# A change to a kernel

A Trainium2 kernel in Tile for eight cores. Each change is traced through the code before it is run; then its result is given, and at the end why.

## The inputs

From the reference program:

~~~python
kernel_name = 'mk_conv_preact_d2_conv_nchw256_c8e142'
~~~

The reference program's inputs, by name, type and shape, before any split over the cores:

~~~text
x: bfloat16 [8, 256, 96, 96]
L0_conv_w1: bfloat16 [256, 256]
L0_conv_b1: bfloat16 [256]
L0_conv_w2: bfloat16 [256, 256]
L0_conv_b2: bfloat16 [256]
L0_conv_w3: bfloat16 [256, 256]
L0_conv_b3: bfloat16 [256]
L0_conv_w_out: bfloat16 [256, 256]
L0_conv_temperature: bfloat16 [8, 1, 1]
L1_conv_Wq: bfloat16 [32, 256]
L1_conv_bq: bfloat16 [32]
L1_conv_Wk: bfloat16 [32, 256]
L1_conv_bk: bfloat16 [32]
L1_conv_Wv: bfloat16 [256, 256]
L1_conv_bv: bfloat16 [256]
~~~

## The kernel

This version passes the check below. Parts that the changes do not touch are left out, as marked.

~~~python
import math
import concourse.bass as bass
from concourse import mybir
from concourse.libnrt import PhysicalAddress, get_dma_mask_from_physical, logical_to_physical_core_id
from concourse.masks import make_block_diagonal, make_identity
AF = mybir.ActivationFunctionType
OP = mybir.AluOpType
AX = mybir.AxisListType
BF = mybir.dt.bfloat16
F32 = mybir.dt.float32
ET = mybir.EngineType
B, C, H, W = 8, 256, 96, 96
N = H * W
NC = 8
NS = N // NC
NT = NS // 128
NH = 3
TW = NS // NH
GN = 8 * N
RW = H // NC
BW = 1024 + 8
XW = 2 * RW * RW + 2 * RW
ZB = 2
LAND = 3
LAG = 7.0
QUEUE = 4
EARLY = 2
PI = math.pi
RANK = {"gath": -10000}
for kinds, rank in (
    ("hT hC hM hE hX xh", -160),
    ("c cT rs tb tab", 180),
    ("u s a", -70),
    ("z", -690),
    ("y x1", -550),
    ("ss sm sta", -160),
    ("xp xt", -45),
    ("gp var std nm Ws bp bqk kp h k", -380),
    ("kx kxm kxa", -430),
    ("kr kg ap at qn qp qT", 210),
    ("f o", -130),
    ("cred", -2000),
    ("done", 670),
):
    RANK.update((k, rank) for k in kinds.split())
GROUPS = [list(range(8))]
SYNC = mybir.DependencyInfo(mybir.DependencyClass.Sync, mybir.DependencyReason.DATA)
class Plan:
    def __init__(self, rings):
        self.size = dict(rings)
        self.ops = []
    def op(self, engine, us, fn, need=(), out=None, take=None, free=(), also=(), lag=0.2, table=None):
        takes = list(also) + ([(take, out)] if take else [])
        self.ops.append(dict(engine=engine, us=us, fn=fn, pri=100 * out[1] + RANK[out[0]], need=list(need), out=out, takes=takes, free=list(free), lag=lag, table=table))
    def emit(self):
        todo = sorted(range(len(self.ops)), key=lambda i: (self.ops[i]["pri"], i))
        at, idle, table, taken, gone = {}, {}, None, {r: [] for r in self.size}, {}
        now = 0.0
        def open_(ring, n):
            t, size = taken[ring], self.size[ring]
            return all(gone.get(t[j], 1e9) <= now for j in range(max(len(t) - size, 0), len(t) + n - size))
        while todo:
            picked = None
            for i in todo:
                o = self.ops[i]
                if idle.get(o["engine"], 0.0) > now or any(at.get(k, 1e9) > now for k in o["need"]):
                    continue
                rings = [r for r, _ in o["takes"]]
                if not all(open_(r, rings.count(r)) for r in set(rings)):
                    continue
                picked = i
                break
            if picked is None:
                now = min(t for t in (*idle.values(), *at.values(), *gone.values()) if t > now)
                continue
            o = self.ops[picked]
            todo.remove(picked)
            us = o["us"]
            if o["table"]:
                us += 1.28 if table != o["table"] else 0.0
                table = o["table"]
            for r, k in o["takes"]:
                taken[r].append(k)
            idle[o["engine"]] = now + us
            at[o["out"]] = now + us + o["lag"]
            for k in o["free"]:
                gone[k] = now + us + 0.1
            o["fn"]()
        self.length = now
def input_shard_spec():
    return {}
def kernel(tc, ins, outs):
# ... lines 93 to 95 left out
    PE, ACT, DVE, POOL, SP = nc.tensor, nc.scalar, nc.vector, nc.gpsimd, nc.sync
    pid_s = nc.sync.partition_id()
    pid_a = nc.scalar.partition_id()
    pid_v = nc.vector.partition_id()
    def bc(ap, shape):
        return ap.to_broadcast(shape)
    const = tc.sbuf_pool(name="const", bufs=1)
    with const as cp:
        bvr = cp.tile([1, 256], BF, name="bvr")
        xs = cp.tile([128, B, 2, NS], BF, name="xs")
        xh = cp.tile([128, B, 8, XW], BF, name="xh")
        gath = cp.tile([128, 8, BW], BF, name="gath")
        def rowsums(snd, f, ct, g):
            dst = snd[:, :, 288 + ct * RW + g:288 + ct * RW + g + 4]
            a, c = (bc(t.rearrange("p (u h) -> p u h", u=1), [128, 8, 4]) for t in (f[:, :, H], pre[:, g:g + 4]))
            DVE.tensor_tensor(dst, a, c, OP.mult)
        def shift(b, ps, cc, sem):
            def turn(g):
                p = ps([128, 4, 256], BF)
                for i in range(4):
                    for ct in range(2):
                        PE.transpose(p[:H, i, ct * 128:(ct + 1) * 128], in_=xs[:, b, ct, (g + i) * W:(g + i + 1) * W], identity=ident[:])
                xT = cp.tile([H, 4, 256], BF, name="xT", tag="xT", bufs=2)
                for i in (0, 2):
                    ACT.copy(xT[:, i:i + 2], p[:H, i:i + 2])
                return xT
            snd = cp.tile([128, 8, XW], BF, name="snd", tag="snd", bufs=2)
# ... lines 123 to 134 left out
            inc = cc.remote_dma_broadcast_einops(xh[:, b], snd[:], remote_sem=sem, rearrange="R p S f -> S p R f")
            cc.wait_inc(sem, inc, acquire=[xh[:, b]])
            yield
        psA = tc.psum_pool(name="psA", bufs=1)
        sbA = tc.sbuf_pool(name="sbA", bufs=1)
        pa = psA.__enter__()
        sa = sbA.__enter__()
        rows = sa.tile([1, 3 * 256 + 64 + 8], BF, name="rows")
        WO = sa.tile([128, 2, 256], BF, name="WO")
        WV = sa.tile([128, 2, 256], BF, name="WV")
        W1 = sa.tile([128, 2, 256], BF, name="W1")
        W2 = sa.tile([128, 2, 256], BF, name="W2")
        W3 = sa.tile([128, 2, 256], BF, name="W3")
        WQ = sa.tile([32, 256], BF, name="WQ")
        WK = sa.tile([32, 256], BF, name="WK")
        sbX = tc.sbuf_pool(name="sbX", bufs=1)
        sx_ = sbX.__enter__()
        X = sx_.tile([128, 2, H, W], BF, name="X")
# ... lines 153 to 156 left out
        def ld(r, eng):
            src = xb if eng is SP else xb2
            for j in range(2):
                eng.dma_start(out=X[:, j, r[0]:r[1], :], in_=src[:, j, r[0]:r[1], :])
        ld(lo[0], SP)
        ld(hi[0], ACT)
        for nm, t in (("L0_conv_w1", W1), ("L0_conv_w2", W2), ("L0_conv_w3", W3)):
# ... lines 164 to 166 left out
        for nm in ("L0_conv_b1", "L0_conv_b2", "L0_conv_b3", "L1_conv_bq", "L1_conv_bk"):
# ... lines 168 to 187 left out
        ident = cp.tile([128, 128], BF, name="ident")
        make_identity(nc, ident[:])
        nident = cp.tile([128, 128], BF, name="nident")
        DVE.tensor_scalar(nident[:], ident[:], -1.0, None, OP.mult)
        identf = sa.tile([128, 128], F32, name="identf")
        DVE.tensor_copy(identf[:], ident[:])
        ones = cp.tile([128, 128], BF, name="ones")
        DVE.memset(ones[:], 1.0)
        onesf = cp.tile([1, 1], F32, name="onesf")
        DVE.memset(onesf[:], 1.0)
        def tp(shape, dt=F32):
            return pa.tile(shape, dt, tag="tp", bufs=4, name="tp")
        W12T = sa.tile([128, 2, 512], BF, name="W12T")
        WOT = cp.tile([128, 2, 256], BF, name="WOT")
        WVT = cp.tile([128, 2, 256], BF, name="WVT")
        WQKT = cp.tile([128, 2, 64], BF, name="WQKT")
        def wtrans(src, dst, o0):
            p = tp([128, 2, 256], BF)
            for k in range(2):
                for m in range(2):
                    PE.transpose(p[:, k, m * 128:(m + 1) * 128], in_=src[:, m, k * 128:(k + 1) * 128], identity=ident[:])
            ACT.copy(dst[:, :, o0:o0 + 256], p[:])
        psG = tc.psum_pool(name="psG", bufs=1)
        pg = psG.__enter__()
        G = [pg.tile([128, 512], F32, name=f"G{i}", tag=f"G{i}") for i in range(4)]
        NEO = 4
        EOs = [sx_.tile([128, 2, 2, 258], BF, name=f"EO{i}") for i in range(NEO)]
        for t in EOs:
            POOL.memset(t[:, :, :, 256:258], 1.0)
        ez = sx_.tile([128, 2, 2, W], BF, name="ez")
        oz = sx_.tile([128, 2, 2, W], BF, name="oz")
        EH = sx_.tile([128, 2, 2, 258], BF, name="EH")
        chunks = [(i, min(i + 6, 48)) for i in range(1, 48, 6)]
        views = {}
        def evenodd(ck):
            if ck < len(chunks):
                h0, h1 = chunks[ck]
                nh = h1 - h0
                e = sx_.tile([128, 2, 6, W], BF, name="e", tag="e", bufs=2)
# ... lines 227 to 245 left out
        def turn2(i):
# ... lines 247 to 253 left out
            EO = EOs[i % NEO]
# ... lines 255 to 261 left out
        def gram(i):
            ck, two, _ = work[i]
            EO = lt = EOs[i % NEO]
# ... lines 265 to 267 left out
            for q, (_, n) in enumerate(two):
                st, last = i == 0 and q == 0, i + 1 == len(work) and q + 1 == len(two)
                l, r = lt[:, q], EO[:, q]
                PE.matmul(G[0][:, 0:257], lhsT=l[:n, 0, 0:128], rhs=r[:n, 0, 0:257], start=st, stop=last)
                PE.matmul(G[1][:, 0:129], lhsT=l[:n, 0, 128:256], rhs=r[:n, 0, 128:257], start=st, stop=last)
                PE.matmul(G[2][:, 0:256], lhsT=l[:n, 1, 0:128], rhs=r[:n, 1, 0:256], start=st, stop=last)
                PE.matmul(G[3][:, 0:128], lhsT=l[:n, 1, 128:256], rhs=r[:n, 1, 128:256], start=st, stop=last)
        with tc.manual_schedule(engines={ET.PE, ET.Activation, ET.DVE}):
            evenodd(0)
            evenodd(1)
            AHEAD = 2
# ... lines 279 to 281 left out
                    if work[i][2]:
                        evenodd(work[i][0] + 2)
                if i >= AHEAD:
                    gram(i - AHEAD)
        sbX.__exit__(None, None, None)
        wtrans(W1, W12T, 0)
        wtrans(W2, W12T, 256)
        g8 = cp.tile([128, 128], F32, name="g8")
        make_block_diagonal(nc, g8[:], 8)
        bd32 = cp.tile([128, 128], F32, name="bd32")
        make_block_diagonal(nc, bd32[:], 32)
        def itile(pool_, shape, name, pattern, base, mul, mask=None):
            ti = sa.tile(shape, mybir.dt.int32, name=name + "i")
            POOL.iota(ti[:], pattern=pattern, base=base, channel_multiplier=mul)
            if mask:
                DVE.tensor_scalar(ti[:], ti[:], mask, None, OP.bitwise_and)
            t = pool_.tile(shape, F32, name=name)
            DVE.tensor_copy(t[:], ti[:])
            return t
# ... lines 301 to 305 left out
        e0 = sa.tile([128, 128], F32, name="e0")
        DVE.tensor_scalar(e0[:], cyc[:], 0.0, 1.0 / 32, OP.is_equal, OP.mult)
        DVE.tensor_tensor(e0[:], e0[:], bd32[:], OP.mult)
        ang = sa.tile([128, 2, 128], F32, name="ang")
        pi_ = sa.tile([128, 128], mybir.dt.int32, name="pi_")
# ... lines 311 to 319 left out
        FC = sa.tile([128, 2, 128], BF, name="FC")
        DVE.scalar_tensor_tensor(FC[:], ang[:], 1.0 / 32, bc(bd32[:].rearrange("p (u d) -> p u d", u=1), [128, 2, 128]), OP.mult, OP.mult)
        sc_h = sa.tile([128, 2, H], F32, name="sc_h")
        scr = sa.tile([128, 2, H], F32, name="scr")
# ... lines 324 to 326 left out
        SEL = cp.tile([8, 4, 3, 8, 4], BF, name="SEL")
        sel = sa.tile([8, 4, H], BF, name="sel")
        r4i = sa.tile([8, 1], mybir.dt.int32, name="r4i")
        POOL.iota(r4i[:], pattern=[[1, 1]], base=0, channel_multiplier=1)
        DVE.tensor_scalar(r4i[:], r4i[:], 3, None, OP.bitwise_and)
        r4f = sa.tile([8, 5], F32, name="r4f")
# ... lines 333 to 335 left out
        selt = sa.tile([8, H], F32, name="selt")
# ... lines 337 to 340 left out
        hown = sa.tile([128, RW], F32, name="hown")
        DVE.tensor_copy(hown[:], hcol[:, bass.ds(pid_v * RW, RW)])
        DVE.tensor_scalar(hown[:], hown[:], 1e-3, None, OP.max)
        pre = cp.tile([128, RW], F32, name="pre")
        ACT.activation(pre[:], hown[:], AF.Sin, scale=PI / 96)
        DVE.tensor_scalar(pre[:], pre[:], 1.0 / 96, None, OP.mult)
        hp = sa.tile([RW, 1], F32, name="hp")
        DVE.tensor_copy(hp[:], hrow[:, bass.ds(pid_v * RW, 1)])
        DVE.tensor_scalar(hp[:], hp[:], 1e-3, None, OP.max)
        prp = sa.tile([RW, 1], F32, name="prp")
        ACT.activation(prp[:], hp[:], AF.Sin, scale=PI / 96)
        th = sa.tile([RW, 2, 2 * H - 1], F32, name="th")
# ... lines 353 to 358 left out
        tr = sa.tile([RW, 2 * H], BF, name="tr")
# ... lines 360 to 363 left out
        CT = cp.tile([H, RW, H + 1], BF, name="CT")
# ... lines 365 to 367 left out
        cols = cp.tile([128, 8], F32, name="cols")
        one1 = ones[0:1, 0:1]
        def col(dst, row_ap):
            PE.matmul(dst, lhsT=row_ap, rhs=one1, start=True, stop=True)
        rrow = sa.tile([1, 2, 4, 32], BF, name="rrow")
# ... lines 373 to 379 left out
        for i, nm in enumerate(("L1_conv_bq", "L1_conv_bk")):
            PE.matmul(cols_p[:, 320 + 32 * i:352 + 32 * i], lhsT=ones[0:1, :], rhs=rows[0:1, off[nm]:off[nm] + 32], start=True, stop=True)
        for ct in range(2):
# ... lines 383 to 386 left out
        b3c = sa.tile([128, 2], BF, name="b3c")
        DVE.tensor_copy(b3c[:], cols_p[:, 2:4])
        bqkb = cp.tile([128, 64], F32, name="bqkb")
        DVE.tensor_copy(bqkb[:], cols_p[:, 320:384])
        b2b = sa.tile([128, 64], F32, name="b2b")
        DVE.tensor_copy(b2b[:], cols_p[:, 64:128])
        st = sa.tile([128, 4], F32, name="st")
        junk = sa.tile([128, 128], F32, name="junk")
        dg = sa.tile([128, 4], F32, name="dg")
# ... lines 396 to 404 left out
        ur = sa.tile([1, 2, 256], F32, name="ur")
# ... lines 406 to 411 left out
        mom = sa.tile([128, 4], F32, name="mom")
        DVE.tensor_scalar(mom[:], gs[:, 0:4], 1.0 / GN, None, OP.mult)
        var = sa.tile([128, 2], F32, name="var")
# ... lines 415 to 418 left out
        s1 = sa.tile([128, 2], F32, name="s1")
        DVE.reciprocal(s1[:], var[:])
        dm = sa.tile([128, 2], F32, name="dm")
        DVE.scalar_tensor_tensor(dm[:], st[:, 0:2], 1.0 / N, mom[:, 0:2], OP.mult, OP.subtract)
        dmb = sa.tile([128, 2], BF, name="dmb")
        DVE.tensor_copy(dmb[:], dm[:])
        nm = sa.tile([128, 2, 2], BF, name="nm")
        DVE.tensor_scalar(nm[:, :, 0], mom[:, 0:2], -1.0, None, OP.mult)
        DVE.scalar_tensor_tensor(nm[:, :, 1], mom[:, 0:2], -1.0, nm[:, :, 0], OP.mult, OP.subtract)
        WsT = sa.tile([128, 2, 512], BF, name="WsT")
        for j in range(2):
            DVE.tensor_scalar(WsT[:, j], W12T[:, j], s1[:, j:j + 1], None, OP.mult)
        Qs = sa.tile([128, 384], F32, name="Qs")
        ACT.copy(Qs[:, 0:256], G[2][:, 0:256])
        ACT.copy(Qs[:, 256:384], G[3][:, 0:128])
        SR = sa.tile([128, 2, 2, 256], BF, name="SR")
# ... lines 435 to 444 left out
        prod = sa.tile([128, 2, 512], BF, name="prod")
# ... lines 446 to 454 left out
        T = sa.tile([128, 2, 256], BF, name="T")
        ACT.copy(T[:].rearrange("p a b -> p (a b)"), tp_[:])
        bp = tp([128, 512])
        for ct in range(2):
# ... lines 459 to 461 left out
        for ct, p0, cs, c0 in heads:
            for k in range(2):
                PE.matmul(bp[p0:p0 + 32, 256 + cs.start:256 + cs.stop], lhsT=bc(dmb[:, k:k + 1], [128, 32]), rhs=WsT[:, k, c0:c0 + 32], start=k == 0, stop=k == 1)
        be1 = sa.tile([128, 2], F32, name="be1")
        DVE.tensor_tensor(be1[:], bp[:, 0:2], cols[:, 0:2], OP.add)
        be2 = sa.tile([128, 64], F32, name="be2")
        DVE.tensor_tensor(be2[:], bp[:, 256:320], b2b[:], OP.add)
        nbe1 = sa.tile([128, 2], F32, name="nbe1")
        DVE.tensor_scalar(nbe1[:], be1[:], 2.0 * N, None, OP.mult)
        npp = tp([128, 512])
        for ct in range(2):
            for k in range(2):
                PE.matmul(npp[:, ct:ct + 1], lhsT=prod[:, k, ct * 128:(ct + 1) * 128], rhs=ones[:, 0:1], start=k == 0, stop=k == 1)
        for ct, p0, cs, c0 in heads:
            for k in range(2):
                PE.matmul(npp[p0:p0 + 32, 256 + cs.start:256 + cs.stop], lhsT=ones[:, 0:32], rhs=prod[:, k, c0:c0 + 32], start=k == 0, stop=k == 1)
        nq = sa.tile([128, 2], F32, name="nq")
# ... lines 479 to 481 left out
        nk = sa.tile([128, 64], F32, name="nk")
# ... lines 483 to 494 left out
        L = sa.tile([128, 2, 32], F32, name="L")
        mx = sa.tile([128, 2], F32, name="mx")
        sm = sa.tile([128, 2], F32, name="sm")
        A = sa.tile([128, 2, 128], BF, name="A")
        for ct, p0, cs, c0 in heads:
            for k in range(2):
                PE.matmul(qk[p0:p0 + 32, cs], lhsT=WsT[:, k, c0 - 256:c0 - 224], rhs=T[:, k, c0 - 256:c0 - 224], start=k == 0, stop=k == 1)
        for ct in range(2):
# ... lines 503 to 506 left out
        for ct in range(2):
# ... lines 508 to 510 left out
        for ct in range(2):
            DVE.scalar_tensor_tensor(A[:, ct].rearrange("p (u d) -> p u d", u=4), bc(L[:, ct:ct + 1], [128, 4, 32]), sm[:, ct:ct + 1], bd4, OP.mult, OP.mult)
        GT = sa.tile([128, 2, 2, 128], BF, name="GT")
        gp = tp([128, 2, 2, 128])
        for ct in range(2):
# ... lines 516 to 518 left out
        mine = sa.tile([128, BW], BF, name="mine")
        mineM = mine[:, 0:1024].rearrange("p (k m) -> p k m", k=2)
        cf = sa.tile([128, 4], F32, name="cf")
# ... lines 522 to 527 left out
        for q in range(4):
            sl = slice(q * 128, (q + 1) * 128)
            PE.matmul(c1p[:, q:q + 1], lhsT=GT[:, q // 2, q % 2], rhs=b3c[:, q // 2:q // 2 + 1], start=True, stop=False)
            for k in range(2):
                for z in range(2):
                    PE.matmul(c1p[:, q:q + 1], lhsT=mineM[:, k, sl], rhs=nm[:, k, z:z + 1], start=False, stop=k == 1 and z == 1)
        DVE.tensor_copy(cf[:], c1p[:, 0:4])
        DVE.tensor_copy(mine[:, 1024:1028], cf[:])
        DVE.tensor_tensor(mine[:, 1028:1032], cf[:], mine[:, 1024:1028], OP.subtract)
        with tc.collective(replica_groups=GROUPS, shared_outs=[gath[:]], sems=1) as cc:
            inc = cc.remote_dma_broadcast_einops(gath[:], mine[:], remote_sem=cc.sems[0], repeat="R p f -> S p R f")
            cc.wait_inc(cc.sems[0], inc, acquire=[gath[:]])
        wtrans(WO, WOT, 0)
        wtrans(WV, WVT, 0)
# ... lines 542 to 546 left out
        with tc.collective(replica_groups=GROUPS, shared_outs=[xh[:]], sems=EARLY, stream="x") as ccx:
            for b in range(EARLY):
                for _ in shift(b, lambda sh, dt: pS.tile(sh, dt, tag="sh", bufs=4, name="sh"), ccx, ccx.sems[b]):
                    pass
        psS.__exit__(None, None, None)
        psA.__exit__(None, None, None)
        sbA.__exit__(None, None, None)
        with tc.sbuf_pool(name="sbB", bufs=1) as sb, tc.psum_pool(name="psB", bufs=1) as pb:
            def sml(shape, dt=F32):
                return pb.tile(shape, dt, tag="ps", bufs=8, name="ps")
            def t_(name, shape, dt, bufs=2):
                return sb.tile(shape, dt, name=name, tag=name, bufs=bufs)
            stas = [sb.tile([128, 8, 4], F32, name=f"sta{i}") for i in range(4)]
            kxas = [sb.tile([128, 8, 128], BF, name=f"kxa{i}") for i in range(2)]
            lands = [sb.tile([128, 7, NS], BF, name=f"land{i}") for i in range(LAND)]
            shared = [t[:] for t in (*stas, *kxas, *lands, xh)]
            plan = Plan({"sml": 8, "t": 2, "z": ZB, "x1T": 2, "snd": 2, "xT": 2, "tab": 2, "rs": 2, "h": 1, "kxa": 2})
            op = plan.op
            op("NET", 6.0, lambda: None, out=("gath", 0))
            stores = []
            def store(dst, src):
                i = SP.dma_start(out=dst, in_=src, cond=(pid_s == 0)).ins
                if len(stores) >= QUEUE:
                    tc.add_manual_dep(i, stores[-QUEUE].name, SYNC, reason="short queue")
                stores.append(i)
            def shift_ops(b):
                d = {}
                def turn(g):
                    def pe():
                        d["p", g] = p = sml([128, 4, 256], BF)
                        d["xT", g] = cp.tile([H, 4, 256], BF, name="xT", tag="xT", bufs=2)
                        for i in range(4):
                            for ct in range(2):
                                PE.transpose(p[:H, i, ct * 128:(ct + 1) * 128], in_=xs[:, b, ct, (g + i) * W:(g + i + 1) * W], identity=ident[:])
                    def dve():
                        DVE.tensor_copy(d["xT", g][:], d["p", g][:H])
                    op("PE", 0.54, pe, out=("hT", b, g), take="sml", also=[("xT", ("hC", b, g))])
                    op("DVE", 0.6, dve, need=[("hT", b, g)], out=("hC", b, g), free=[("hT", b, g)])
                def mul(g, ct):
                    def pe():
                        if g == 0 and ct == 0:
                            d["snd"] = cp.tile([128, 8, XW], BF, name="snd", tag="snd", bufs=2)
                        d["f", g, ct] = f = sml([128, 4, 128])
                        for i in range(4):
                            PE.matmul(f[:, i, 0:H + 1], lhsT=d["xT", g][:, i, ct * 128:(ct + 1) * 128], rhs=CT[:, g + i], start=True, stop=True)
                    def act():
                        f = d["f", g, ct]
                        dst = d["snd"][:, :, ct * 144:(ct + 1) * 144].rearrange("p s (m h) -> p s m h", h=RW)[:, :, :, g:g + 4]
                        ACT.copy(dst.rearrange("p s m h -> p h s m"), f[:, :, H - 1::-1].rearrange("p h (s m) -> p h s m", s=8))
                    def dve():
                        rowsums(d["snd"], d["f", g, ct], ct, g)
                    op("PE", 0.21, pe, need=[("hC", b, g)], out=("hM", b, g, ct), take="sml", free=[("hC", b, g)] if ct else [],
                       also=[("snd", ("hS", b))] if g == 0 and ct == 0 else [])
                    op("ACT", 0.37, act, need=[("hM", b, g, ct)], out=("hE", b, g, ct))
                    op("DVE", 0.07, dve, need=[("hM", b, g, ct), ("hE", b, g, ct)], out=("hX", b, g, ct), free=[("hM", b, g, ct)])
                def send():
                    sem = cc.sems[4 * B + b]
                    inc = cc.remote_dma_broadcast_einops(xh[:, b], d["snd"][:], remote_sem=sem, rearrange="R p S f -> S p R f")
                    cc.wait_inc(sem, inc, acquire=[xh[:, b]])
                for g in range(0, RW, 4):
                    turn(g)
                for g in range(0, RW, 4):
                    for ct in range(2):
                        mul(g, ct)
                op("POOL", 0.5, send, need=[("hX", b, g, ct) for g in range(0, RW, 4) for ct in range(2)], out=("xh", b), lag=8.0, free=[("hS", b)])
            def sum_ops(b):
                d = {}
                gM = gath[:, b, 0:1024].rearrange("p (k m) -> p k m", k=2)
                x1 = xs[:, b]
                have = [("gath", 0)] + ([("xh", b)] if b >= EARLY else [])
                def c_pe():
                    d["cTp"] = sml([8, 128], BF)
                    PE.transpose(d["cTp"][:], in_=gath[:, b, 1024:1032], identity=ident[:])
                def c_dve():
                    d["cT"] = t_("cT", [8, 128], BF)
                    DVE.tensor_copy(d["cT"][:], d["cTp"][:])
                def sums_act():
                    d["rs"] = rs = t_("rs", [128, 2, 3, 8, 4], BF)
                    for k in range(2):
                        ACT.copy(rs[:, k], xh[:, b, :, 288 + RW * k:288 + RW * (k + 1)].rearrange("p r (j h) -> p j r h", j=3))
                def tab_pe():
                    d["tbp"] = tbp = sml([H, 4, 128])
                    for k in range(2):
                        PE.matmul(tbp[:].rearrange("p q c -> p (q c)"), lhsT=d["rs"][:, k].rearrange("p j r h -> p (j r h)"), rhs=gM[:, k], start=k == 0, stop=k == 1)
                    for q in range(4):
                        PE.matmul(tbp[:, q], lhsT=SEL[:, q].rearrange("p j r h -> p (j r h)"), rhs=d["cT"][:], start=False, stop=True, skip_group_check=True)
                def tab_dve():
                    d["tab"] = t_("tab", [H, 4, 128], BF)
                    DVE.tensor_copy(d["tab"][:], d["tbp"][:])
                op("PE", 0.1, c_pe, need=have, out=("c", b), take="sml", also=[("tab", ("tab", b))])
                op("DVE", 0.13, c_dve, need=[("c", b)], out=("cT", b), free=[("c", b)])
                op("ACT", 0.25, sums_act, need=have[1:], out=("rs", b), take="rs")
                op("PE", 0.8, tab_pe, need=[("cT", b), ("rs", b)], out=("tb", b), take="sml", free=[("rs", b)])
                op("DVE", 0.6, tab_dve, need=[("tb", b)], out=("tab", b), free=[("tb", b)])
                def unit(ct, ri):
                    q, m = 2 * ct + ri, 2 * ct + 1 - ri
                    def pe():
                        if q == 0:
                            d["z"] = t_("z", [128, 2, NS], BF, ZB)
                        if ri:
                            d["t", ct] = t_("t", [128, 1, NS], BF, 2)
                        for h in range(NH):
                            d["re", q, h] = re = sml([128, RW * 8, 4])
                            for k in range(2):
                                rhs = xh[:, b, :, k * 144:(k + 1) * 144].rearrange("p r (m h) -> p m r h", h=RW)[:, :, :, 4 * h:4 * h + 4]
                                PE.matmul(re[:].rearrange("p u h -> p (u h)"), lhsT=gM[:, k, m * 128:(m + 1) * 128], rhs=rhs, start=k == 0, stop=k == 1)
                        for h in range(NH):
                            g = slice(32 * h, 32 * h + 32)
                            one = (ident if ri else nident)[g, g].rearrange("p (o u) -> p o u", o=1)
                            PE.matmul(d["re", q, h][:].rearrange("p (m r) h -> p m (r h)", m=RW), lhsT=d["tab"][g, q], rhs=bc(one, [32, RW, 32]), start=False, stop=True, skip_group_check=True)
                    def evac(h):
                        def act():
                            dst = (d["t", ct][:, 0] if ri else d["z"][:, ct]).rearrange("p (u j h) -> p u j h", j=3, h=4)[:, :, h]
                            ACT.activation(dst, d["re", q, h][:], AF.Square)
                        op("ACT", 0.38, act, need=[("u", b, q)], out=("s", b, q, h), free=[("u", b, q, h)])
                    op("PE", 1.4, pe, need=[("tab", b)] + ([("u", b, q - 1)] if ri else []), out=("u", b, q), free=[("tab", b)] if q == 3 else [],
                       also=[("sml", ("u", b, q, h)) for h in range(NH)] + ([("t", ("t", b, ct))] if ri else []) + ([] if q else [("z", ("z", b))]))
                    for h in range(NH):
                        evac(h)
                def add(ct):
                    def pool():
                        z = d["z"][:, ct]
                        POOL.tensor_tensor(z, z, d["t", ct][:, 0], OP.add)
                    op("POOL", 1.3, pool, need=[("s", b, 2 * ct + r, h) for r in range(2) for h in range(NH)], out=("a", b, ct), free=[("t", b, ct)])
                def root():
                    ACT.activation(d["z"][:], d["z"][:], AF.Sqrt)
                for ct in range(2):
                    for ri in range(2):
                        unit(ct, ri)
                    add(ct)
                op("ACT", 2.1, root, need=[("a", b, 0), ("a", b, 1)], out=("z", b), table=3)
                def wout(ct, h):
                    cs = slice(h * TW, (h + 1) * TW)
                    def pe():
                        d["y", ct, h] = y = sml([128, TW])
                        for k in range(2):
                            PE.matmul(y[:], lhsT=WOT[:, k, ct * 128:(ct + 1) * 128], rhs=d["z"][:, k, cs], start=k == 0, stop=k == 1)
                    def dve():
                        if ct == 0 and h == 0:
                            d["stp"] = t_("stp", [128, 2, NH], F32)
                        x1h = x1[:, ct, cs]
                        DVE.scalar_tensor_tensor(x1h, d["y", ct, h][:], 1.0, x1h, OP.mult, OP.add, accum_out=d["stp"][:, ct, h:h + 1])
                    op("PE", 0.4, pe, need=[("z", b)], out=("y", b, ct, h), take="sml", free=[("z", b)] if ct and h == NH - 1 else [])
                    op("DVE", 0.47, dve, need=[("y", b, ct, h)] + ([("x1", b, 0, 0)] if ct or h else []), out=("x1", b, ct, h), free=[("y", b, ct, h)])
                def squares(ct):
                    def act():
                        if ct == 0:
                            d["stm"] = t_("stm", [128, 4], F32)
                        sq = t_("sq", [128, NS], BF, 1)
                        ACT.activation(sq[:], x1[:, ct], AF.Square, accum_out=d["stm"][:, 2 + ct:3 + ct])
                    op("ACT", 1.15, act, need=[("x1", b, ct, h) for h in range(NH)] + ([("ss", b, 0)] if ct else []), out=("ss", b, ct))
                def sums():
                    DVE.tensor_reduce(d["stm"][:, 0:2], d["stp"][:], AX.X, OP.add)
                for ct in range(2):
                    for h in range(NH):
                        wout(ct, h)
                    squares(ct)
                op("DVE", 0.07, sums, need=[("x1", b, c, h) for c in range(2) for h in range(NH)] + [("ss", b, 0)], out=("sm", b))
                def send():
                    sta = d["sta"] = stas[b % 4]
                    inc = cc.remote_dma_broadcast_einops(sta[:], d["stm"][:], remote_sem=cc.sems[b], repeat="R p f -> S p R f")
                    cc.wait_inc(cc.sems[b], inc, acquire=[sta[:]])
                op("POOL", 0.1, send, need=[("ss", b, 0), ("ss", b, 1), ("sm", b)], out=("sta", b), lag=LAG)
                def turn(g):
                    def pe():
                        d["xp", g] = p = sml([128, 3, 256], BF)
                        if g == 0:
                            d["x1T"] = t_("x1T", [128, NT, 256], BF, 2)
                        for q in range(3):
                            n0 = g * 384 + q * 128
                            for ct in range(2):
                                PE.transpose(p[:, q, ct * 128:(ct + 1) * 128], in_=x1[:, ct, n0:n0 + 128], identity=ident[:])
                    def dve():
                        DVE.tensor_copy(d["x1T"][:, g * 3:g * 3 + 3], d["xp", g][:])
                    op("PE", 0.4, pe, need=[("x1", b, c, g) for c in range(2)] + ([("xp", b, 0)] if g else []), out=("xp", b, g), take="sml",
                       also=[("x1T", ("x1T", b))] if g == 0 else [])
                    op("DVE", 0.47, dve, need=[("xp", b, g)] + ([("xt", b, g - 1)] if g else []), out=("xt", b, g), free=[("xp", b, g)])
                for g in range(3):
                    turn(g)
                def gp_pe():
                    d["gp"] = gp = sml([128, 32])
                    PE.matmul(gp[:], lhsT=g8[:], rhs=d["sta"][:].rearrange("p r f -> p (r f)"), start=True, stop=True)
                def gp_dve():
                    gp = d["gp"]
                    mom = t_("mom", [128, 4], F32)
                    DVE.tensor_reduce(mom[:], gp[:].rearrange("p (r f) -> p f r", f=4), AX.X, OP.add)
                    DVE.tensor_scalar(mom[:], mom[:], 1.0 / GN, None, OP.mult)
                    d["var"] = var = t_("var", [128, 2], F32)
                    DVE.tensor_tensor(var[:], mom[:, 0:2], mom[:, 0:2], OP.mult)
                    DVE.tensor_tensor(var[:], mom[:, 2:4], var[:], OP.subtract)
                    DVE.tensor_scalar(var[:], var[:], 0.0, 1e-5, OP.max, OP.add)
                    d["mom"] = mom
                def std_act():
                    d["std"] = t_("std", [128, 2], F32)
                    ACT.activation(d["std"][:], d["var"][:], AF.Sqrt)
                def nm_dve():
                    d["nmf"] = nmf = t_("nmf", [128, 2], F32)
                    DVE.tensor_scalar(nmf[:], d["mom"][:, 0:2], -1.0, None, OP.mult)
                    d["nm"] = nm = t_("nm", [128, 2, 2], BF)
                    DVE.tensor_copy(nm[:, :, 0], nmf[:])
                    DVE.tensor_tensor(nm[:, :, 1], nmf[:], nm[:, :, 0], OP.subtract)
                def ws_dve():
                    d["sc"] = t_("sc", [128, 2], F32, 3)
                    DVE.reciprocal(d["sc"][:], d["std"][:])
                    d["Ws"] = Ws = t_("Ws", [128, 2, 64], BF)
                    for k in range(2):
                        DVE.tensor_scalar(Ws[:, k], WQKT[:, k], d["sc"][:, k:k + 1], None, OP.mult)
# ... lines 754 to 758 left out
                def bp_pe():
                    d["bp"] = bp = sml([128, 64])
                    for k in range(2):
                        for z in range(2):
                            PE.matmul(bp[:], lhsT=bc(d["nm"][:, k, z:z + 1], [128, 128]), rhs=d["Ws"][:, k], start=k == 0 and z == 0, stop=k == 1 and z == 1)
                def bp_dve():
                    d["bqk"] = bqk = t_("bqk", [128, 1, 64], F32)
                    DVE.tensor_tensor(bqk[:, 0], d["bp"][:], bqkb[:], OP.add)
                op("PE", 0.15, bp_pe, need=[("Ws", b), ("nm", b)], out=("bp", b), take="sml")
                op("DVE", 0.1, bp_dve, need=[("bp", b)], out=("bqk", b), free=[("bp", b)])
                def qk(g, n0, n1):
                    def pe():
                        if g == 0:
                            d["h"] = t_("h", [128, NT, 64], F32, 1)
                        d["kp", g] = kp = sml([128, n1 - n0, 64])
                        for n in range(n0, n1):
                            for k in range(2):
                                PE.matmul(kp[:, n - n0], lhsT=x1[:, k, n * 128:(n + 1) * 128], rhs=d["Ws"][:, k], start=k == 0, stop=k == 1)
                    def dve():
                        DVE.tensor_tensor(d["h"][:, n0:n1], d["kp", g][:], bc(d["bqk"][:], [128, n1 - n0, 64]), OP.add)
                    op("PE", 0.034 * 2 * (n1 - n0), pe, need=[("Ws", b)] + ([("kp", b, 0)] if g else []), out=("kp", b, g), take="sml",
                       also=[] if g else [("h", ("h", b))])
                    op("DVE", 0.42 - 0.06 * g, dve, need=[("kp", b, g), ("bqk", b)] + ([("h", b, 0)] if g else []), out=("h", b, g), free=[("kp", b, g)])
                qk(0, 0, 5)
                qk(1, 5, 9)
                def soft():
                    d["qk"] = t_("qk", [128, NT, 64], BF, 3)
                    ACT.activation(d["qk"][:], d["h"][:], AF.Softplus)
                op("ACT", 0.65, soft, need=[("h", b, 0), ("h", b, 1)], out=("k", b), free=[("h", b)], table=24)
                def kx_pe():
                    d["kx"] = kx = sml([128, 3, 32])
                    for g in range(3):
                        for n in range(NT):
                            lt = ones[:] if g == 2 else d["x1T"][:, n, g * 128:(g + 1) * 128]
                            PE.matmul(kx[:, g], lhsT=lt, rhs=d["qk"][:, n, 32:64], start=n == 0, stop=n == NT - 1)
                def kx_dve():
                    kx = d["kx"]
                    ks = t_("ks", [128, 32], F32)
                    DVE.tensor_copy(ks[:], kx[:, 2])
                    d["kxm"] = kxm = t_("kxm", [128, 4, 32], BF)
                    for ct in range(2):
                        DVE.scalar_tensor_tensor(kxm[:, ct], ks[:], d["nmf"][:, ct:ct + 1], kx[:, ct], OP.mult, OP.add)
                    DVE.tensor_copy(kxm[:, 2], ks[:])
                    DVE.tensor_tensor(kxm[:, 3], ks[:], kxm[:, 2], OP.subtract)
                def kx_send():
                    d["kxa"] = kxa = kxas[b % 2]
                    inc = cc.remote_dma_broadcast_einops(kxa[:], d["kxm"][:].rearrange("p a b -> p (a b)"), remote_sem=cc.sems[B + b], repeat="R p f -> S p R f")
                    cc.wait_inc(cc.sems[B + b], inc, acquire=[kxa[:]])
                op("PE", 0.72, kx_pe, need=[("k", b)] + [("xt", b, g) for g in range(3)], out=("kx", b), take="sml", free=[("x1T", b)])
                op("DVE", 0.65, kx_dve, need=[("kx", b)], out=("kxm", b), free=[("kx", b)])
                op("POOL", 0.1, kx_send, need=[("kxm", b)], out=("kxa", b), lag=LAG, take="kxa")
                def kr_pe():
                    d["kr"] = kr = sml([128, 128])
                    for r in range(8):
                        PE.matmul(kr[:], lhsT=ident[:], rhs=d["kxa"][:, r], start=r == 0, stop=r == 7)
                def kr_dve():
                    kr = d["kr"]
                    d["kse"] = kse = t_("kse", [128, 1, 32], F32)
                    DVE.tensor_scalar(kse[:, 0], kr[:, 96:128], 1e-6, None, OP.add)
                    DVE.tensor_tensor(kse[:, 0], kse[:, 0], kr[:, 64:96], OP.add)
                    ksl = t_("ksl", [1, 1, 32], F32)
                    DVE.tensor_copy(ksl[:, 0], kr[0:1, 96:128])
                    d["ksb"] = ksb = t_("ksb", [1, 3, 32], BF)
                    DVE.tensor_tensor(ksb[:], bc(ksl[:], [1, 3, 32]), bc(kr[0:1, 64:96].rearrange("p (u d) -> p u d", u=1), [1, 3, 32]), OP.add)
                    d["kg"] = kg = t_("kg", [128, 2, 3, 32], BF)
                    for ct in range(2):
                        src = kr[:, ct * 32:(ct + 1) * 32].rearrange("p (u d) -> p u d", u=1)
                        DVE.tensor_scalar(kg[:, ct], bc(src, [128, 3, 32]), d["sc"][:, ct:ct + 1], None, OP.mult)
                op("PE", 0.53, kr_pe, need=[("kxa", b)], out=("kr", b), take="sml", free=[("kxa", b)])
                op("DVE", 1.05, kr_dve, need=[("kr", b)], out=("kg", b), free=[("kr", b)])
                def at_pe():
                    d["ap"] = ap_ = sml([96, 256])
                    for k in range(2):
                        PE.matmul(ap_[:], lhsT=d["kg"][:, k].rearrange("p a b -> p (a b)"), rhs=WVT[:, k], start=k == 0, stop=False)
                    PE.matmul(ap_[:], lhsT=d["ksb"][:].rearrange("p a b -> p (a b)"), rhs=bvr[:], start=False, stop=True)
                def at_act():
                    d["at4"] = at4 = t_("at4", [96, 256], BF)
                    ACT.copy(at4[:], d["ap"][:])
                op("PE", 0.4, at_pe, need=[("kg", b)], out=("ap", b), take="sml")
                op("ACT", 0.26, at_act, need=[("ap", b)], out=("at", b), free=[("ap", b)])
                def dn_dve():
                    q = d["qk"][:, :, 0:32]
                    w = t_("w", [128, NT, 32], F32, 1)
                    DVE.tensor_tensor(w[:], q, bc(d["kse"][:], [128, NT, 32]), OP.mult)
                    rd = t_("rd", [128, NT, 1], F32)
                    DVE.tensor_reduce(rd[:, :, 0], w[:], AX.X, OP.add)
                    DVE.reciprocal(rd[:], rd[:])
                    d["qn"] = qn = t_("qn", [128, NT, 32], BF)
                    DVE.tensor_tensor(qn[:], q, bc(rd[:], [128, NT, 32]), OP.mult)
                def qt_pe():
                    d["qp"] = qp = sml([96, 3, 128], BF)
                    for i in range(3):
                        PE.transpose(qp[:, i], in_=d["qn"][:, 3 * i:3 * i + 3].rearrange("p n d -> p (n d)"), identity=ident[:])
                def qt_act():
                    d["qT"] = qT = t_("qT", [96, 3, 128], BF)
                    ACT.copy(qT[:], d["qp"][:])
                op("DVE", 1.25, dn_dve, need=[("kg", b)], out=("qn", b))
                op("PE", 0.2, qt_pe, need=[("qn", b)], out=("qp", b), take="sml")
                op("ACT", 0.4, qt_act, need=[("qp", b)], out=("qT", b), free=[("qp", b)])
                def fin(ct):
                    def pe():
                        for h in range(NH):
                            ps_ = slice(32 * h, 32 * h + 32)
                            d["fo", ct, h] = f = sml([128, TW])
                            PE.matmul(f[:], lhsT=d["at4"][ps_, ct * 128:(ct + 1) * 128], rhs=d["qT"][ps_].rearrange("p i n -> p (i n)"), start=True, stop=True)
                    def evac(h):
                        def dve():
                            x1h = x1[:, ct].rearrange("p (i j n) -> p j i n", i=3, j=3)[:, h]
                            DVE.tensor_tensor(x1h, d["fo", ct, h][:].rearrange("p (i n) -> p i n", i=3), x1h, OP.add)
                        op("DVE", 0.47, dve, need=[("f", b, ct)], out=("o", b, ct, h), free=[("f", b, ct, h)])
                    op("PE", 0.25, pe, need=[("at", b), ("qT", b)], out=("f", b, ct), also=[("sml", ("f", b, ct, h)) for h in range(NH)])
                    for h in range(NH):
                        evac(h)
                def deliver(ct):
                    i = 2 * b + ct
                    land = lands[i % LAND]
                    def credit():
                        d["free", ct] = cc.remote_sem_update_broadcast(cc.sems[5 * B + 1 + i], release=[land[:]]).ins.remote_sem_inc()
                    def send():
                        if i >= LAND:
                            cc.wait_inc(cc.sems[5 * B + 1 + i], d["free", ct], acquire_for_writing=[land[:]], block_collective=True)
                        sem, sent = cc.sems[2 * B + i], cc.sems[5 * B]
                        for arm in tc.SwitchCoreId([ET.Pool], n=256):
                            me = arm.logical % 8
                            if me == 0:
                                cc.wait_inc(sem, 3 * 16 + 4 * 8, acquire=[land[:]])
                                continue
                            root = logical_to_physical_core_id(arm.logical - me, arm.node_id_4)
                            to = PhysicalAddress.from_phys(root % 128)
                            mask = get_dma_mask_from_physical(arm.pa.phys, root)
                            cc.remote_dma(
                                land[:, me - 1], x1[:, ct], remote_sem=sem, local_sem=sent,
                                pid=to.pnc, routing_id=to.rid, dma_engine_mask=mask,
                            )
                            if i + 1 == 2 * B:
                                cc.wait_inc(sent, 2 * B * mask.bit_count(), block_collective=True)
                        ob = out[b].rearrange("(j c) h w -> c j (h w)", j=2)[:, ct]
                        store(ob[:, 0:NS], x1[:, ct])
                        for r in range(7):
                            store(ob[:, (r + 1) * NS:(r + 2) * NS], land[:, r])
                    if ct and b + 2 < B:
                        behind = [("ss", b + 2, 0), ("ss", b + 2, 1), ("sm", b + 2)]
                    else:
                        behind = [("kxm", b + 1)] if b + 1 < B else []
                    op("POOL", 1.0, send, need=[("o", b, ct, h) for h in range(NH)] + behind + ([("cred", b, ct)] if i >= LAND else []), out=("done", b, ct))
                    if i >= LAND:
                        op("POOL", 0.3, credit, need=[("done", (i - 1) // 2, (i - 1) % 2)], out=("cred", b, ct), lag=LAG)
                for ct in range(2):
                    fin(ct)
                    deliver(ct)
            with tc.collective(replica_groups=GROUPS, shared_outs=shared, sems=7 * B + 1) as cc, tc.manual_schedule(engines={ET.PE, ET.Activation, ET.DVE}):
                for b in range(EARLY, B):
                    shift_ops(b)
                for b in range(B):
                    sum_ops(b)
                plan.emit()
~~~

## The check

Each version is built for the chip and then run in the instruction-level simulator with its race detector on. The run must end, and the outputs must be finite and agree with the reference within bounds. A version can fail by a data race, a semaphore race, a deadlock, NaN or inf, wrong values, a read of memory that it has not written, or a refusal by the build. The simulator fills memory that was never written with NaN and refuses most reads of bytes that still belong to an earlier tile. Tile gives a tile its slot at its first write; tiles of one tag take their slots in the order in which the code first writes them, while other ready work may be reordered; a deadlock over slots is found when the kernel is built.

## Change 1, to the kernel above

~~~diff
--- before.py
+++ after.py
@@ -21,26 +21,26 @@
 BW = 1024 + 8
 XW = 2 * RW * RW + 2 * RW
 ZB = 2
-LAND = 3
+PLACE = (0, 1, 2, 3, 0, 1, 2, 3, 0, 1, 4, 2, 3, 0, 1, 4)
 LAG = 7.0
 QUEUE = 4
 EARLY = 2
 PI = math.pi
 RANK = {"gath": -10000}
 for kinds, rank in (
-    ("hT hC hM hE hX xh", -160),
-    ("c cT rs tb tab", 180),
+    ("hT hC hM hE hX xh", -510),
+    ("c cT rs tb tab", -200),
     ("u s a", -70),
-    ("z", -690),
-    ("y x1", -550),
-    ("ss sm sta", -160),
-    ("xp xt", -45),
-    ("gp var std nm Ws bp bqk kp h k", -380),
-    ("kx kxm kxa", -430),
-    ("kr kg ap at qn qp qT", 210),
-    ("f o", -130),
-    ("cred", -2000),
-    ("done", 670),
+    ("z", 190),
+    ("y x1", -7250),
+    ("ss sm sta", -770),
+    ("xp xt", 105),
+    ("gp var std nm Ws bp bqk kp h k", -950),
+    ("kx kxm kxa", -4010),
+    ("kr kg ap at qn qp qT", -1110),
+    ("f o", 300),
+    ("cred", -2450),
+    ("done", 1900),
 ):
     RANK.update((k, rank) for k in kinds.split())
 GROUPS = [list(range(8))]
@@ -288,7 +288,7 @@
         wtrans(W2, W12T, 256)
         g8 = cp.tile([128, 128], F32, name="g8")
         make_block_diagonal(nc, g8[:], 8)
-        bd32 = cp.tile([128, 128], F32, name="bd32")
+        bd32 = sa.tile([128, 128], F32, name="bd32")
         make_block_diagonal(nc, bd32[:], 32)
         def itile(pool_, shape, name, pattern, base, mul, mask=None):
             ti = sa.tile(shape, mybir.dt.int32, name=name + "i")
@@ -557,10 +557,12 @@
             def t_(name, shape, dt, bufs=2):
                 return sb.tile(shape, dt, name=name, tag=name, bufs=bufs)
             stas = [sb.tile([128, 8, 4], F32, name=f"sta{i}") for i in range(4)]
-            kxas = [sb.tile([128, 8, 128], BF, name=f"kxa{i}") for i in range(2)]
-            lands = [sb.tile([128, 7, NS], BF, name=f"land{i}") for i in range(LAND)]
+            kxas = [sb.tile([128, 8, 128], BF, name=f"kxa{i}") for i in range(3)]
+            lands = [sb.tile([128, 7, NS], BF, name=f"land{i}") for i in range(3)]
+            spare = [xh[:, o:o + 4].rearrange("p b r x -> p (b r x)")[:, 0:7 * NS].rearrange("p (r n) -> p r n", n=NS) for o in (0, 4)]
+            places = [lands[i][:] for i in range(3)] + spare
             shared = [t[:] for t in (*stas, *kxas, *lands, xh)]
-            plan = Plan({"sml": 8, "t": 2, "z": ZB, "x1T": 2, "snd": 2, "xT": 2, "tab": 2, "rs": 2, "h": 1, "kxa": 2})
+            plan = Plan({"sml": 8, "t": 2, "z": ZB, "x1T": 2, "snd": 2, "xT": 2, "tab": 2, "rs": 1, "h": 1, "kxa": 3})
             op = plan.op
             op("NET", 6.0, lambda: None, out=("gath", 0))
             stores = []
@@ -621,7 +623,7 @@
                     d["cT"] = t_("cT", [8, 128], BF)
                     DVE.tensor_copy(d["cT"][:], d["cTp"][:])
                 def sums_act():
-                    d["rs"] = rs = t_("rs", [128, 2, 3, 8, 4], BF)
+                    d["rs"] = rs = t_("rs", [128, 2, 3, 8, 4], BF, 1)
                     for k in range(2):
                         ACT.copy(rs[:, k], xh[:, b, :, 288 + RW * k:288 + RW * (k + 1)].rearrange("p r (j h) -> p j r h", j=3))
                 def tab_pe():
@@ -667,7 +669,7 @@
                     def pool():
                         z = d["z"][:, ct]
                         POOL.tensor_tensor(z, z, d["t", ct][:, 0], OP.add)
-                    op("POOL", 1.3, pool, need=[("s", b, 2 * ct + r, h) for r in range(2) for h in range(NH)], out=("a", b, ct), free=[("t", b, ct)])
+                    op("POOL", 2.35, pool, need=[("s", b, 2 * ct + r, h) for r in range(2) for h in range(NH)], out=("a", b, ct), free=[("t", b, ct)])
                 def root():
                     ACT.activation(d["z"][:], d["z"][:], AF.Sqrt)
                 for ct in range(2):
@@ -701,7 +703,7 @@
                     for h in range(NH):
                         wout(ct, h)
                     squares(ct)
-                op("DVE", 0.07, sums, need=[("x1", b, c, h) for c in range(2) for h in range(NH)] + [("ss", b, 0)], out=("sm", b))
+                op("DVE", 0.07, sums, need=[("x1", b, c, h) for c in range(2) for h in range(NH)] + [("ss", b, 0)] + ([("kg", b - 3)] if b >= 3 else []), out=("sm", b))
                 def send():
                     sta = d["sta"] = stas[b % 4]
                     inc = cc.remote_dma_broadcast_einops(sta[:], d["stm"][:], remote_sem=cc.sems[b], repeat="R p f -> S p R f")
@@ -801,7 +803,7 @@
                     DVE.tensor_copy(kxm[:, 2], ks[:])
                     DVE.tensor_tensor(kxm[:, 3], ks[:], kxm[:, 2], OP.subtract)
                 def kx_send():
-                    d["kxa"] = kxa = kxas[b % 2]
+                    d["kxa"] = kxa = kxas[b % 3]
                     inc = cc.remote_dma_broadcast_einops(kxa[:], d["kxm"][:].rearrange("p a b -> p (a b)"), remote_sem=cc.sems[B + b], repeat="R p f -> S p R f")
                     cc.wait_inc(cc.sems[B + b], inc, acquire=[kxa[:]])
                 op("PE", 0.72, kx_pe, need=[("k", b)] + [("xt", b, g) for g in range(3)], out=("kx", b), take="sml", free=[("x1T", b)])
@@ -843,7 +845,7 @@
                     rd = t_("rd", [128, NT, 1], F32)
                     DVE.tensor_reduce(rd[:, :, 0], w[:], AX.X, OP.add)
                     DVE.reciprocal(rd[:], rd[:])
-                    d["qn"] = qn = t_("qn", [128, NT, 32], BF)
+                    d["qn"] = qn = t_("qn", [128, NT, 32], BF, 1)
                     DVE.tensor_tensor(qn[:], q, bc(rd[:], [128, NT, 32]), OP.mult)
                 def qt_pe():
                     d["qp"] = qp = sml([96, 3, 128], BF)
@@ -871,17 +873,17 @@
                         evac(h)
                 def deliver(ct):
                     i = 2 * b + ct
-                    land = lands[i % LAND]
+                    land = places[PLACE[i]]
                     def credit():
-                        d["free", ct] = cc.remote_sem_update_broadcast(cc.sems[5 * B + 1 + i], release=[land[:]]).ins.remote_sem_inc()
+                        d["free", ct] = cc.remote_sem_update_broadcast(cc.sems[5 * B + 1 + i], release=[land]).ins.remote_sem_inc()
                     def send():
-                        if i >= LAND:
-                            cc.wait_inc(cc.sems[5 * B + 1 + i], d["free", ct], acquire_for_writing=[land[:]], block_collective=True)
+                        if i >= 3:
+                            cc.wait_inc(cc.sems[5 * B + 1 + i], d["free", ct], acquire_for_writing=[land], block_collective=True)
                         sem, sent = cc.sems[2 * B + i], cc.sems[5 * B]
                         for arm in tc.SwitchCoreId([ET.Pool], n=256):
                             me = arm.logical % 8
                             if me == 0:
-                                cc.wait_inc(sem, 3 * 16 + 4 * 8, acquire=[land[:]])
+                                cc.wait_inc(sem, 3 * 16 + 4 * 8, acquire=[land])
                                 continue
                             root = logical_to_physical_core_id(arm.logical - me, arm.node_id_4)
                             to = PhysicalAddress.from_phys(root % 128)
@@ -900,9 +902,10 @@
                         behind = [("ss", b + 2, 0), ("ss", b + 2, 1), ("sm", b + 2)]
                     else:
                         behind = [("kxm", b + 1)] if b + 1 < B else []
-                    op("POOL", 1.0, send, need=[("o", b, ct, h) for h in range(NH)] + behind + ([("cred", b, ct)] if i >= LAND else []), out=("done", b, ct))
-                    if i >= LAND:
-                        op("POOL", 0.3, credit, need=[("done", (i - 1) // 2, (i - 1) % 2)], out=("cred", b, ct), lag=LAG)
+                    op("POOL", 1.0, send, need=[("o", b, ct, h) for h in range(NH)] + behind + ([("cred", b, ct)] if i >= 3 else []), out=("done", b, ct))
+                    if i >= 3:
+                        last = {3: [("u", 3, 3)], 4: [("u", 7, 3)]}.get(PLACE[i], []) if PLACE[i] not in PLACE[:i] else []
+                        op("POOL", 0.3, credit, need=[("done", (i - 2) // 2, (i - 2) % 2)] + last, out=("cred", b, ct), lag=LAG)
                 for ct in range(2):
                     fin(ct)
                     deliver(ct)
~~~

### Trace

**Step 1, the hunks.**
- `PLACE` replaces `LAND`, mapping sixteen deliveries onto five landing places. The ranks change, and so does emission order.
- `bd32` moves from pool `cp` to pool `sa`.
- `kxas` grows to 3. `spare` makes two views of `xh`; `places` lists three lands and the two views. Ring `rs` becomes 1, ring `kxa` 3.
- Tag `rs` gets 1 buffer.
- The POOL add estimate becomes 2.35.
- `sm(b)` now needs `kg(b-3)`.
- `kx_send` uses `kxas[b % 3]`.
- Tag `qn` gets 1 buffer.
- `deliver` uses `places[PLACE[i]]`. The credit needs `done(i-2)`, plus `u(3,3)` or `u(7,3)` at the first use of a spare.

**Step 2, spare shapes.** XW = 2·144+24 = 312. `xh[:, o:o+4]` holds 4·8·312 = 9984 elements per partition; the view takes 7·1152 = 8064. It is contiguous and in bounds, and reaches batches o to o+3 (8064/2496 = 3.23). `xh` is in `shared`, and views 0:4 and 4:8 are disjoint.

**Step 3, can a landing overwrite live `xh`?** Place 3 is first used at i=3, place 4 at i=10. Readers of `xh[:, b]` are `sums_act` (before `tab(b)`, hence before every `u(b,q)`) and the `unit` matmuls. The credit for i=3 needs `u(3,3)`. Could `u(2,3)` be emitted after it? The z ring of 2 means `u(3,0)` requires z(1) freed, so b=0 and 1 are over. Between b=2 and 3 units may interleave, but the lower b has lower `pri`, and `u(b,q)` with odd q needs `u(b,q-1)`. The t ring hands its next slot to b=2 first as well. Thus `u(2,3)` leads. The credit's `release=[land]` then orders it behind those PE reads, and senders wait `cc.sems[5 * B + 1 + i]` first. Incoming `xh` writes for b=2,3 were acquired before `tab`. For i=10 the same argument holds with `u(7,3)`.

**Step 4, reuse of places.** By `PLACE`, earlier users are: 4←0, 5←1, 6←2, 7←3, 8←4, 9←5, 11←6, 12←7, 13←8, 14←9, 15←10. `cred(i)` needs `done(i-2)`, and `done(i-2)` needs its own credit, so same-parity users chain: cred(7)→done(5)→done(3). For i=11 the earlier user 6 has other parity. cred(11) needs done(9), which needs `ss(6)` and o(4,1); done(6) needs o(3,0), kxm(4) and done(4), all a batch earlier. For 15←10: cred(15) needs done(13), which needs kxm(7). That is sta(7) with 7 us lag plus several more after `u(7,3)`, about 22 us. done(10) needs cred(10), about 8 us after `u(7,3)`. The order holds by margin, not by an edge.

**Step 5, the last wait.** At i=15 senders wait `2 * B * mask.bit_count()` on `sent`, so done(14) must precede done(15) on Pool. Formerly cred(15) needed done(14); now it needs done(13). cred(14) needs done(12), cred(15) needs done(13); done(12) and done(13) both wait for kxm(7), and 12 has the lower index. Then o(7,0) precedes o(7,1), as f(7,0) is listed first. o(7) comes more than 7 us after kxm(7), through the kxa lag and `kr`, `kg`, `qn`, `qT`; cred(14) takes about 7.3 us after done(12). So done(14) should be picked first, though only the planner's times say so.

**Step 6, `kxas` across cores.** Core A's kxa(b) lands in core B's `kxas[b % 3]`, last read by B's `kr(b-3)`. A's kxm(b) follows from sta(b) of every core. B's sta(b) follows B's `sums(b)`, now emitted behind kr_dve(b-3) on DVE, which waited for the PE `kr`. The DVE queue is strict FIFO by the Trainium skill's PSUM page. That is the purpose of the added `("kg", b - 3)`, and it closes the slot. Local use agrees with ring size 3.

**Step 7, `stas` with b % 4.** A's sta(4) follows A's kg(1), hence B's kxa(1), which B sends after gp(1) and thus after gp(0) on PE. The slot was read.

**Step 8, does the new need deadlock tag slots?** `stp` has 2 buffers: x1(b+2) writes the slot whose reader is `sums(b)`, both on DVE in manual order. If `sums(b)`, held by kg(b-3), fell behind x1(b+2,0,0), DVE would wait on itself, and `y x1` has rank -7250. kg(b-3) comes roughly 22–25 us after sm(b-3); ACT work of about 15 us per batch puts x1(b+2) five batches, about 75 us, after x1(b-3). No inversion. The z ring limits early batches, where the need is absent below b=3.

**Step 9, one-buffer tags.** `rs` ring 1 matches `bufs` 1, freed by `tb`. `qn` is unplanned: dn(b+1) may be emitted in the 0.2 lag before qt_pe(b). It then waits for that PE read, which depends on nothing behind dn(b+1) unless PE or `sml` is held long; nothing printed forces such a cycle. `sc` and `qk` with 3 buffers: Ws(b) and soft(b) come after sm(b), hence kg(b-3); dn(b-3) follows that at -1110, well before soft(b) some 8 us later. Settled.

**Step 10, `bd32`.** Printed readers are `e0`, `FC` and, through `bd4`, `A`, all before `sbA.__exit__`. `gp_pe` reads `g8`, still in `cp`. Lines 754–758 are unseen.

**Step 11, space in phase B.** Bytes per partition, 32-byte padding. cp: xs 36864, xh 39936, gath 16512, snd 9984, xT 4096, bvr 512, ident/nident/ones 768, onesf 32, WOT/WVT/WQKT 2304, g8 512, SEL 768, pre 64, CT 2336, cols 32, bqkb 256: 114976. sb: stas 512, kxas 6144, lands 48384, cT/rs/tab 2944, z 9216, t 4608, sq 2304, x1T 9216, Ws/bqk 1024, h 2304, qk 3456, ks through kg 2432, at4 1024, w 1152, qn 576, qT 1536, small ones about 672: 97504. Sum 212480 against about 212,800. It fits by about 300 on the printed tiles, a net growth of 576 (+2048 −512 −384 −576). In phase A `bd32` merely changes pool.

**Step 12, weighing.** No certain fault was found. The residual risks are the thin space margin, then planner order replacing edges for done(14)/done(15) and place 4. The riskiest new access is the remote write into `xh`, closed by `last` with `u(3,3)`/`u(7,3)` and `release=[land]`. A pass is the likelier forecast; failing that, a deadlock or a space refusal.

Verdict before the run: it passes the check (chance of passing: 73 in 100).

### Result

The version passed the check.

## Why change 1 passed

A near version failed with a data race:

~~~text
concourse.bass_interp.WorkerRaceCondition: Worker process crashed during simulation: 1 (exit code 1), 2 (exit code 1), 3 (exit code 1), 4 (exit code 1), 6 (exit code 1), 7 (exit code 1), 8 (exit code 1)
Worker 1 raised bass_rust.RaceCondition: Multi-core race on kxa1_1182: prior op issued by core 7, current op issued by core 7 (detected on core 0)
WRITE(kxa1_1182) without proper synchronization with prior op WRITE(kxa1_1182) that updates collective_16_88 to 8, but this WRITE only waited on collective_16_88 >= 0.
[cut]
~~~

From that version to this one (the hunks that bear on the fault; 3 others are left out):

~~~diff
--- before.py
+++ after.py
@@ -29,17 +29,17 @@
 RANK = {"gath": -10000}
 for kinds, rank in (
-    ("hT hC hM hE hX xh", -160),
-    ("c cT rs tb tab", 180),
+    ("hT hC hM hE hX xh", -510),
+    ("c cT rs tb tab", -200),
     ("u s a", -70),
-    ("z", -690),
-    ("y x1", -550),
-    ("ss sm sta", -160),
-    ("xp xt", -45),
-    ("gp var std nm Ws bp bqk kp h k", -380),
-    ("kx kxm kxa", -430),
-    ("kr kg ap at qn qp qT", 210),
-    ("f o", -130),
-    ("cred", -2000),
-    ("done", 670),
+    ("z", 190),
+    ("y x1", -7250),
+    ("ss sm sta", -770),
+    ("xp xt", 105),
+    ("gp var std nm Ws bp bqk kp h k", -950),
+    ("kx kxm kxa", -4010),
+    ("kr kg ap at qn qp qT", -1110),
+    ("f o", 300),
+    ("cred", -2450),
+    ("done", 1900),
 ):
     RANK.update((k, rank) for k in kinds.split())
@@ -558,10 +558,10 @@
                 return sb.tile(shape, dt, name=name, tag=name, bufs=bufs)
             stas = [sb.tile([128, 8, 4], F32, name=f"sta{i}") for i in range(4)]
-            kxas = [sb.tile([128, 8, 128], BF, name=f"kxa{i}") for i in range(2)]
+            kxas = [sb.tile([128, 8, 128], BF, name=f"kxa{i}") for i in range(3)]
             lands = [sb.tile([128, 7, NS], BF, name=f"land{i}") for i in range(3)]
             spare = [xh[:, o:o + 4].rearrange("p b r x -> p (b r x)")[:, 0:7 * NS].rearrange("p (r n) -> p r n", n=NS) for o in (0, 4)]
             places = [lands[i][:] for i in range(3)] + spare
             shared = [t[:] for t in (*stas, *kxas, *lands, xh)]
-            plan = Plan({"sml": 8, "t": 2, "z": ZB, "x1T": 2, "snd": 2, "xT": 2, "tab": 2, "rs": 2, "h": 1, "kxa": 2})
+            plan = Plan({"sml": 8, "t": 2, "z": ZB, "x1T": 2, "snd": 2, "xT": 2, "tab": 2, "rs": 1, "h": 1, "kxa": 3})
             op = plan.op
             op("NET", 6.0, lambda: None, out=("gath", 0))
@@ -704,5 +704,5 @@
                         wout(ct, h)
                     squares(ct)
-                op("DVE", 0.07, sums, need=[("x1", b, c, h) for c in range(2) for h in range(NH)] + [("ss", b, 0)], out=("sm", b))
+                op("DVE", 0.07, sums, need=[("x1", b, c, h) for c in range(2) for h in range(NH)] + [("ss", b, 0)] + ([("kg", b - 3)] if b >= 3 else []), out=("sm", b))
                 def send():
                     sta = d["sta"] = stas[b % 4]
@@ -804,5 +804,5 @@
                     DVE.tensor_tensor(kxm[:, 3], ks[:], kxm[:, 2], OP.subtract)
                 def kx_send():
-                    d["kxa"] = kxa = kxas[b % 2]
+                    d["kxa"] = kxa = kxas[b % 3]
                     inc = cc.remote_dma_broadcast_einops(kxa[:], d["kxm"][:].rearrange("p a b -> p (a b)"), remote_sem=cc.sems[B + b], repeat="R p f -> S p R f")
                     cc.wait_inc(cc.sems[B + b], inc, acquire=[kxa[:]])
~~~

The easiest place to break is a remote push into `kxas` before the receiver has finished with that slot. The ring `"kxa": 3` and `free=[("kxa", b)]` order only the sending core's own plan, and `cc.wait_inc` without `block_collective` executes nothing itself: this core's later accesses to the acquired buffer wait for the count, not a peer's push. A peer's permission must therefore come through a message that the sender's push waits for.

The new `("kg", b - 3)` supplies it. `kr_dve(b-3)` waits for PE to have read `kxas[b % 3]`, and `sums(b)` sits behind it on the in-order DVE queue. `send` pushes the `stm` that `sums` wrote. Every core's `gp_pe(b)` waits for all `sta(b)`, and `kxm(b)` follows from it. So no core pushes kxa(b) until every core has consumed kxa(b-3).

The near version had two slots, `kxas[b % 2]`, and no such need. Its message names two WRITEs to `kxa1` issued by core 7, the later having waited only on `collective_16_88 >= 0`: likely batches b and b+2. In the original kernel no printed `need` made that edge either. Likely the plan's order and the credits behind `done(i-1)` covered it. The ranks changed too, so no run isolates one line. The deciding rule, that a push needs a waited chain from the receiver's last use, comes from the code and message.

On a chip. No chip run of this version is shown, and a pass in the simulator leaves that open.

The trace in hindsight. The forecast was right. Step 6 decided it: it followed the peer's `kr(b-3)` through `sums(b)` and `sta(b)` to the next push, the pair the near version lost. One claim in step 4 is false: it says that `done(i-2)` needs its own credit, but `done(2)` has none, since only `i >= 3` takes one, so the reuse 4←0 has no chain to `done(0)` and rests on the plan's order. The byte sums recount to 114976, 97504 and 212480.

Step 4 is also incomplete: besides 11←6 and 15←10, the pairs 12←7, 13←8 and 14←9 also change parity and were not traced. Steps 4, 5 and 8 rest on planner times, and step 9 leaves the unplanned `qn` wait to "nothing printed forces". The pass settles space, the slot doubts and these orders for this schedule only. Step 10 could not see lines 754–758. Step 12 named the `xh` landing as riskiest, though the kxa slot was the one a near version broke.

To carry over. When a rotating buffer is pushed into by other cores and ranks or credits change, trace from the receiver's last read of the slot, through a waited message, to the sender's next push; a local ring or `free` entry does not order peers.
